# A change to a kernel

A Trainium2 kernel in raw Bass. Each change is traced through the code before it is run; then its result is given, and at the end why.

## The inputs

From the reference program:

~~~python
kernel_name = 'mk_decoder_postln_d1_seqx_r4_7a6ce6'
~~~

The reference program's inputs, by name, type and shape:

~~~text
x: float32 [4, 512, 256]
ctx_1024: float32 [4, 512, 256]
L0_attn_Wq: float32 [256, 256]
L0_attn_bq: float32 [256]
L0_attn_Wk: float32 [256, 256]
L0_attn_bk: float32 [256]
L0_attn_Wv: float32 [256, 256]
L0_attn_bv: float32 [256]
L0_attn_Wo: float32 [256, 256]
L0_attn_bo: float32 [256]
L0_xattn_Wq: float32 [256, 256]
L0_xattn_bq: float32 [256]
L0_xattn_Wk: float32 [256, 256]
L0_xattn_bk: float32 [256]
L0_xattn_Wv: float32 [256, 256]
L0_xattn_bv: float32 [256]
L0_xattn_Wo: float32 [256, 256]
L0_xattn_bo: float32 [256]
L0_ffn_gate_w: float32 [256, 8]
L0_ffn_gate_b: float32 [8]
L0_ffn_w1: float32 [8, 256, 1024]
L0_ffn_b1: float32 [8, 1024]
L0_ffn_w2: float32 [8, 1024, 256]
L0_ffn_b2: float32 [8, 256]
L0_ffn_ws1: float32 [256, 1024]
L0_ffn_bs1: float32 [1024]
L0_ffn_ws2: float32 [1024, 256]
L0_ffn_bs2: float32 [256]
~~~

## The kernel

This version passes the check below. Parts that the changes do not touch are left out, as marked.

~~~python
from contextlib import ExitStack
import concourse.bass as bass
from concourse import mybir
F = mybir.dt.float32
FR = mybir.dt.float32r
I32 = mybir.dt.int32
ACT = mybir.ActivationFunctionType
ALU = mybir.AluOpType
AX = mybir.AxisListType.X
P = 128
B, S, D = 4, 512, 256
T = B * S
NT = S // P
KD = D // P
E, HID = 8, 1024
NH = HID // P
# ... lines 17 to 22 stand in the diff
NEG = -3.0e38
EPS = 1e-5
# ... lines 25 to 29 left out
CHUNKS = T // CT
# ... lines 31 to 37 stand in the diff
PARTS = ((0, 0), (0, 1), (1, 0))
PAIRS = HALF // 2
STACK_DMAS = 3 + 2 * 3
# ... lines 41 to 43 left out
def build(nc, x_d, xT_d, cT_d, w_d, brow_d, bcol_d, gate_w_d, gate_b_d,
          w1_d, b1T_d, w2_d, b2_d, ws1_d, bs1T_d, ws2_d, bs2_d, out_d):
    ctx = ExitStack()
    with ctx:
        def sb(name, shape, dt=F, stack=ctx):
            return stack.enter_context(nc.sbuf_tensor(name, shape, dt))
# ... lines 50 to 52 left out
        k_rows = nc.dram_tensor("k_rows", (2, 2, P, S), F, kind="Internal").ap()
        q_rows = nc.dram_tensor("q_rows", (2, 2, P, S), F, kind="Internal").ap()
        pair_out = nc.dram_tensor("pair_out", (2 * T + SLOTS, D), F, kind="Internal").ap()
        X = sb("X", [P, B * NT, D])
        ident = sb("ident", [P, P])
# ... lines 58 to 60 left out
        bcol = sb("bcol", [P, 5, KD])
# ... lines 62 to 70 stand in the diff
        pad_end = sb("pad_end", [P, TILES, 2])
# ... lines 72 to 76 left out
        a_s = sb("a_s", [P, 2, KD, S], FR, att)
        c_s = sb("c_s", [P, 2, KD, S], FR, att)
        q_s = sb("q_s", [P, KD, 2, S], FR, att)
        k_s = sb("k_s", [P, KD, 2, S], FR, att)
# ... lines 81 to 83 left out
        aug = sb("aug", [P, NT, 4, HALF], FR, att)
        augT = sb("augT", [4 * HALF, S], FR, att)
        x_raw = sb("x_raw", [P, KD, S], F, att)
        c_raw = sb("c_raw", [P, KD, S], F, att)
        v_wait = c_raw[:, :, :].rearrange("p k t -> p (k t)").rearrange("p (n d) -> p n d", n=NT)
        res = sb("res", [P, 2, NT, D], F, att)
# ... lines 90 to 95 left out
        lgT = pT_flat[:, KD * S:KD * S + P]
# ... lines 97 to 108 left out
        oT = sb("oT", [P, 2, 2, S], F, turned)
# ... lines 110 to 112 left out
        q1_s = sb("q1_s", [P, 2, KD, S], FR, att)
        att.close()
        EW = 2 * KD * HID
        mo = ExitStack()
        ws = sb("ws", [P, EW], F, mo)
# ... lines 118 to 138 left out
        R = {n: sb("r_" + n, [P, B * NT, E], F, mo) for n in
             ("t0", "oh1", "oh2", "lg2", "mask", "c0", "c1", "pos")}
# ... lines 141 to 166 left out
        ps = ctx.enter_context(nc.psum_tensor("ps", [P, 8, 512], F))
# ... lines 168 to 182 left out
        k_away, q_away, stacked, stacked_late = ([sem(f"s_{n}{h}") for h in range(2)]
# ... lines 184 to 186 left out
        def mm3(pe, out, lhs, rhs, first=True, last=True, check=False):
            for n, (a, b) in enumerate(PARTS):
                m = nc.tensor.matmul(out, lhs(a), rhs(b), start=first and n == 0,
                                     stop=last and n == 2, skip_group_check=check)
            return m
        @block.sync
        def _(sp):
# ... lines 194 to 196 left out
            sp.dma_start(bcol[:, :, :].rearrange("p i k -> p (i k)"), bcol_d).then_inc(s["b_in"], 16)
            sp.dma_start(brow[:, :, :], brow_d.partition_broadcast(P)).then_inc(s["b_in"], 16)
            sp.dma_start(gate_w[:, :, :], gate_w_d.rearrange("(k p) e -> p k e", p=P)).then_inc(s["b_in"], 16)
            sp.dma_start(gate_b[:, :], gate_b_d.rearrange("(p o) -> p o", o=1)).then_inc(s["b_in"], 16)
# ... lines 201 to 206 left out
            sp.wait_ge(s["pad_set"], 4)
# ... lines 208 to 224 stand in the diff
                            r = 32 * sec + 16 * par
                            at = h * HALF + 2 * g0 + par
                            sp.dma_start(q_stack[r:r + 16, at:at + HALF // 2 - 1:2, :].bitcast(F),
                                         q_rows[h, part].rearrange("(g a p) t -> a p g t", g=PAIRS, a=2)
                                         [par][:, g0:g0 + PAIRS // 2, :]).then_inc(part_done[h], 16)
            def aug_rows(b, h):
                sp.wait_ge(s["augT_out"], 2 * b + h + 1)
                for r in range(4):
                    sp.dma_start(q_stack[96 + r:97 + r, h * HALF:(h + 1) * HALF, :].bitcast(F),
# ... lines 234 to 252 stand in the diff
                stack(b, 1)
                if not last:
# ... lines 255 to 269 stand in the diff
            sp.wait_ge(s["pad_out"], 32)
            sp.dma_start(b1T[:, 0:NH], bs1T_d).then_inc(s["eb_in"], 16)
            sp.dma_start(b1T[:, NH:], b1T_d).then_inc(s["eb_in"], 16)
# ... lines 273 to 315 left out
        def _(pool):
# ... lines 317 to 346 left out
            for i in range(4):
                pool.wait_ge(s["wsplit_hi"], i + 1)
                nc.gpsimd.tensor_tensor(W_s[1][:, i, 1, :, :], raw2[:, i, :, :],
                                        W_s[1][:, i, 0, :, :].bitcast(F), ALU.subtract).then_inc(s["wsplit"], 1)
# ... lines 351 to 359 left out
            pool.wait_ge(s["wsplit"], 4)
# ... lines 361 to 369 stand in the diff
                                        brow[:, 2:3, :].broadcast_to([P, NT, D]), ALU.add).then_inc(s["x_kept"], 1)
# ... lines 371 to 381 stand in the diff
                if not last:
                    split(a_s, x_raw, (("x_raw_in", 16 * b + 32), ("qk2_ps", 4 * b + 4)), "xa_hi", "xa_lo", b + 1)
                if not first:
                    pool.wait_ge(s["pv_done"], 8 * 2 * b)
                pool.wait_ge(s["v2_out"], 2 * b + 2)
                nc.gpsimd.tensor_tensor(v_aug[:, :, :, 0:DH], v_wait.rearrange("p n (h d) -> p n h d", d=DH),
                                        brow[:, 1:2, :].rearrange("p o (h d) -> p o h d", d=DH)
# ... lines 389 to 402 stand in the diff
            body(0, True, False)
# ... lines 404 to 411 stand in the diff
            nc.gpsimd.memset(ones[:, :], 1.0).then_inc(s["consts2"], 1)
# ... lines 413 to 475 left out
            for b in range(B):
                if b + 1 < B:
                    y = yl[:, b + 1, :, 0, :]
                    pool.wait_ge(yl_in[b + 1], 16)
                    nc.gpsimd.tensor_tensor(y, y, X[:, NT * (b + 1):NT * (b + 2), :], ALU.add).then_inc(s["f_x"], 1)
                pool.wait_ge(s["f_var"], b + 1)
                nc.gpsimd.tensor_tensor(rstd_f[:, b, :], var_f[:, b, :], half_pow[:, :], ALU.pow).then_inc(s["f_pow"], 1)
        @block.scalar
        def _(act):
            def copy(out, in_, name):
# ... lines 486 to 500 stand in the diff
                if g is not None:
# ... lines 502 to 521 left out
                    turned(3)
# ... lines 523 to 546 stand in the diff
                        w = 2 * P * len(side_blocks(i))
                        bank = 2 if a is None and u % 2 else 4
                        at = 2 * UNITS * c + 2 * u
                        act.wait_ge(s["b_ps"], at + 1)
                        if m >= 2:
                            act.wait_ge(s["pv_done"], 8 * c + m - 1)
                        nc.scalar.activation(pT[:, m % 2, u % 2, 0:2 * P], ps[:, bank, 256:512], ACT.Exp, scale=SCALE2)\
                            .then_inc(s["b_exp"], 1)
                        act.wait_ge(s["b_ps"], at + 2)
                        nc.scalar.activation(pT[:, m % 2, u % 2, 2 * P:2 * P + w], ps[:, bank + 1, 0:w], ACT.Exp,
                                             scale=SCALE2).then_inc(s["b_exp"], 1)
# ... lines 558 to 595 stand in the diff
                act.wait_ge(s["sxT_ps"], c + 1)
# ... lines 597 to 674 left out
        def _(dve):
            def lo_of(out, full, hi, name):
                nc.vector.tensor_tensor(out, full, hi.bitcast(F), ALU.subtract).then_inc(s[name], 1)
            def lo_of_bias(out, full, bias, hi, name):
                nc.vector.scalar_tensor_tensor(out=out, in0=full, scalar=bias, in1=hi.bitcast(F),
                                               op0=ALU.add, op1=ALU.subtract).then_inc(s[name], 1)
# ... lines 681 to 691 left out
            nc.vector.tensor_scalar(bcol[:, 0, :], bcol[:, 0, :], SCALE1, None, ALU.mult).then_inc(s["bq_set"], 1)
# ... lines 693 to 698 left out
            nc.vector.tensor_tensor(brow[:, 0, :], ps[:, 1, 0:D], brow[:, 0, :], ALU.add).then_inc(s["bvo"], 1)
            nc.vector.memset(k_stack[96:P, :, :].bitcast(F), 1.0).then_inc(s["k_ones"], 1)
            def norm_stat(n, slot, c=None):
# ... lines 702 to 738 stand in the diff
                    last = nc.vector.tensor_tensor(res[:, 1, 2 * j:2 * j + 2, :],
# ... lines 740 to 742 left out
            def residual1(b):
                dve.wait_ge(s["p1_den"], b + 1)
                for i in range(NT):
                    if i % 2 == 0:
                        dve.wait_ge(s["w1_ps"], 2 * b + i // 2 + 1)
                    last = nc.vector.scalar_tensor_tensor(
                        out=res[:, 0, i, :], in0=ps[:, i // 2, (i % 2) * D:(i % 2 + 1) * D], scalar=den[:, 1, i:i + 1],
                        in1=X[:, bass.ds(NT * b + i, 1), :].rearrange("p o d -> p (o d)"), op0=ALU.mult, op1=ALU.add)
# ... lines 751 to 764 stand in the diff
# ... lines 765 to 788 left out
                if n is not None:
# ... lines 790 to 795 left out
# ... lines 796 to 821 stand in the diff
            def half(a, c, h, ln=None):
                if a is not None:
                    for u in range(UNITS):
# ... lines 825 to 827 left out
                        dve.wait_ge(s["a_ps"], UNITS * a + u + 1)
                        nc.vector.tensor_reduce(mx[:, n, 2 * p:2 * p + 2, r0:r0 + nb],
                                                ps[:, 2 * (u % 2):2 * (u % 2) + 2, 0:nb * P].rearrange("p h (b k) -> p h b k", k=P),
                                                AX, ALU.max, negate=True).then_inc(s["a_red"], 1)
# ... lines 832 to 851 left out
            def combine(c, h):
                def part(k, lo, hi):
                    x = ps[:, 0:NT, :].rearrange("p n (c g j d) -> p n c (g j) d", c=2, g=2, j=4)
                    return x[:, :, k, :, lo:hi]
                l_loc = part(0, DH, DH + 1).rearrange("p n j o -> p n (j o)")
                l_side = part(1, DH, DH + 1).rearrange("p n j o -> p n (j o)")
                at = 6 * c
                k = [0]
                def link(ins):
                    k[0] += 1
                    ins.then_inc(s["cb_step"], 1)
                    dve.wait_ge(s["cb_step"], at + k[0])
                dve.wait_ge(s["w_exp"], c + 1)
                dve.wait_ge(s["cb_ps"], c + 1)
                nc.vector.reciprocal(cw[:, 3, :, :], l_loc)
                link(nc.vector.tensor_tensor(cw[:, 0, :, :], wloc[:, :, :], l_loc, ALU.mult))
                link(nc.vector.tensor_tensor(cw[:, 1, :, :], cw[:, 0, :, :], l_side, ALU.add))
                link(nc.vector.reciprocal(cw[:, 2, :, :], cw[:, 1, :, :]))
                link(nc.vector.tensor_tensor(cw[:, 0, :, :], wloc[:, :, :], cw[:, 2, :, :], ALU.mult))
                nc.vector.tensor_tensor(cmb[:, :, :, :], part(1, 0, DH),
                                        cw[:, 2, :, :].unsqueeze(3).broadcast_to([P, NT, HALF, DH]), ALU.mult)
                link(nc.vector.tensor_tensor(cw[:, 1, :, :], cw[:, 0, :, :], cw[:, 3, :, :], ALU.add))
                av = attn[:, :, h * P:(h + 1) * P].rearrange("p n (j d) -> p n j d", d=DH)
                link(nc.vector.tensor_tensor(av, part(0, 0, DH),
                                             cw[:, 1, :, :].unsqueeze(3).broadcast_to([P, NT, HALF, DH]), ALU.mult))
                nc.vector.tensor_tensor(av, av, cmb[:, :, :, :], ALU.add).then_inc(s["cb_out"], 1)
# ... lines 878 to 896 stand in the diff
# ... lines 897 to 901 left out
            half(None, 2 * B - 1, 1)
            glue_and_attention1(B - 1, None, 2 * B - 1)
# ... lines 904 to 911 stand in the diff
# ... lines 912 to 1061 left out
        def _(pe):
            def keep_clock(n, w=None, bank=5):
                w = W_s[1][:, 0, 0, :, :].rearrange("p k n -> p (k n)") if w is None else w
                for _ in range(n):
                    nc.tensor.matmul(ps[:, bank, :], w[:, 0:P], w, start=True, stop=True)
            def turn(bank, src, name):
                for n in range(NT):
                    for k in range(KD):
                        m = nc.tensor.transpose(ps[:, bank + k, n * P:(n + 1) * P], src(n)[:, k * P:(k + 1) * P], ident[:, :])
# ... lines 1071 to 1090 stand in the diff
                        for i in range(KD):
# ... lines 1092 to 1096 left out
                        for k in range(KD):
                            m = nc.tensor.matmul(ps[:, 1, 0:D], bcol[:, 2, k:k + 1].broadcast_to([P, P]),
                                                 raw1[:, 3, k, :], start=k == 0, stop=k == KD - 1)
# ... lines 1100 to 1110 stand in the diff
                    if isinstance(n, int) and n == 0:
# ... lines 1112 to 1118 left out
                if n is not None:
                    pe.wait_ge(s["qk1_lo"], 4 * n + 4)
# ... lines 1121 to 1153 left out
                pe.wait_ge(s["ln_res"], done)
            def gate_logits(g, bank):
                pe.wait_ge(s["g_out"], g + 1)
                for k in range(KD):
                    for n in range(NT):
                        m = nc.tensor.matmul(ps[32 * n:32 * n + E, bank, 0:P], gate_w[:, k, :], x2T[:, k, n * P:(n + 1) * P],
                                             start=k == 0, stop=k == KD - 1, skip_group_check=True)
                m.then_inc(s["lg_ps"], 1)
            def gates(g, bank):
                pe.wait_ge(s["lg_out"], g + 1)
# ... lines 1164 to 1206 stand in the diff
                    if i == 0 and (full or g):
                        pe.wait_ge(s["oc_out"], 2 * c + g)
# ... lines 1209 to 1213 left out
                def pv_sides(m):
                    g, i = m // NT, m % NT
                    sides = side_blocks(i)
                    pe.wait_ge(s["b_exp"], 2 * (UNITS * c + 2 * m + 2))
# ... lines 1218 to 1230 left out
                for u in range(UNITS):
# ... lines 1232 to 1246 left out
                    if c is not None:
                        g, i, p = u // 8, (u // 2) % NT, hc * (HALF // 2) + 2 * (u // 8) + u % 2
                        bank = 2 if a is None and u % 2 else 4
                        old = u - 1 if a is not None else u - 2
                        waits = old >= 0 or (a is not None and full)
                        if waits:
                            pe.wait_ge(s["b_exp"], 2 * (UNITS * c + old) + 1)
# ... lines 1254 to 1258 left out
                        if waits:
                            pe.wait_ge(s["b_exp"], 2 * (UNITS * c + old) + 2)
                        w = 2 * len(sides) * P
                        nc.tensor.matmul(ps[:, bank + 1, 0:w].rearrange("p (h n q) -> p h n q", h=2, q=P),
# ... lines 1263 to 1318 stand in the diff
            gates(B - 1, 4)
# ... lines 1320 to 1485 left out
~~~

## The check

Each version is built for the chip and then run in the instruction-level simulator with its race detector on. The run must end, and the outputs must be finite and agree with the reference within bounds. A version can fail by a data race, a semaphore race, a deadlock, NaN or inf, wrong values, a read of memory that it has not written, or a refusal by the build. The simulator fills memory that was never written with NaN and refuses most reads of bytes that still belong to an earlier tile.

## Change 1, to the kernel above

~~~diff
--- before.py
+++ after.py
@@ -17,6 +17,7 @@
 HEADS, DH = 16, 16
 HALF = HEADS // 2
 PT_BANK = (0, 1, 4, 5)
+QK_BANK = (6, 4, 7, 5)
 UNITS = 16
 SCALE1 = 1.0 / 16.0
 SCALE2 = 0.25
@@ -31,7 +32,6 @@
 EARLY = 4
 WARM = 24
 WARM_B = 16
-WARM_Q = 10
 WARM_G = 5
 WARM_E = 20
 ROW = D + 2
@@ -62,9 +62,9 @@
         logits = sb("logits", [P, B * NT, E])
         half_pow = sb("half_pow", [P, NT])
         stats = sb("stats", [P, NT, 6])
-        mv = sb("mv", [P, NT, 2])
-        rstd = sb("rstd", [P, NT])
-        var_eps = sb("var_eps", [P, NT])
+        mv = sb("mv", [P, 2, NT, 2])
+        rstd = sb("rstd", [P, 2, NT])
+        var_eps = sb("var_eps", [P, 2, NT])
         gate_w = sb("gate_w", [P, KD, E])
         gate_b = sb("gate_b", [P, 1])
         pad_no = sb("pad_no", [P, TILES], I32)
@@ -208,17 +208,20 @@
             sp.dma_start(slot_rows[:, 0:D].rearrange("(i p) d -> p i d", p=P),
                          attn[:, 0:1, :].broadcast_to([P, TILES, D])).then_inc(s["pad_out"], 16)
             sp.dma_start(slot_rows[:, D:].rearrange("(i p) d -> p i d", p=P), pad_end[:, :, :]).then_inc(s["pad_out"], 16)
-            def rows_away(b, h):
-                sp.wait_ge(s["qk2_lo"], 4 * b + 2 * h + 1)
-                sp.dma_start(k_rows[h].rearrange("l p t -> p l t"), k_s[:, h, :, :].bitcast(F)).then_inc(k_away[h], 16)
-                sp.wait_ge(s["qk2_lo"], 4 * b + 2 * h + 2)
-                sp.dma_start(q_rows[h].rearrange("l p t -> p l t"), q_s[:, h, :, :].bitcast(F)).then_inc(q_away[h], 16)
+            def rows_away(b, h, rows, src, away, j):
+                for part, ready in enumerate(("qk2_hi", "qk2_lo")):
+                    sp.wait_ge(s[ready], 4 * b + 2 * h + j)
+                    sp.dma_start(rows[h, part], src[:, h, part, :].bitcast(F)).then_inc(away[h], 16)
+            def keys_away(b, h):
+                rows_away(b, h, k_rows, k_s, k_away, 1)
+            def queries_away(b, h):
+                rows_away(b, h, q_rows, q_s, q_away, 2)
             def stack(b, h):
-                sp.wait_ge(k_away[h], 16 * b + 16)
-                for sec, part in enumerate((0, 1, 0)):
+                sp.wait_ge(k_away[h], 32 * b + 32)
+                for sec, part in ((0, 0), (2, 0), (1, 1)):
                     sp.dma_start(k_stack[32 * sec:32 * sec + 32, h * PAIRS:(h + 1) * PAIRS, :].bitcast(F),
                                  k_rows[h, part].rearrange("(g p) t -> p g t", g=PAIRS)).then_inc(stacked[h], 16)
-                sp.wait_ge(q_away[h], 16 * b + 16)
+                sp.wait_ge(q_away[h], 32 * b + 32)
                 for part_done, g0 in ((stacked, 0), (stacked_late, PAIRS // 2)):
                     for par in range(2):
                         for sec, part in enumerate((0, 0, 1)):
@@ -234,19 +237,23 @@
                                  augT[r * HALF:(r + 1) * HALF, :].bitcast(F)).then_inc(s["aug_in"], 16)
             def body(b, first, last):
                 nb = (b + 1) % B
-                if not first:
-                    sp.wait_ge(stacked[1], 16 * STACK_DMAS * b)
-                rows_away(b, 0)
                 if first:
                     sp.wait_ge(s["masks"], 1)
                 else:
                     sp.wait_ge(s["b_ps"], 2 * UNITS * (2 * b - 1))
                 stack(b, 0)
-                rows_away(b, 1)
+                keys_away(b, 1)
+                queries_away(b, 1)
                 if not last:
                     sp.wait_ge(s["xa_lo"], b + 1)
                     sp.dma_start(x_raw[:, :, :], xT_d[:, bass.ts(nb, S)].rearrange("(k p) t -> p k t", p=P))\
                         .then_inc(s["x_raw_in"], 16)
+                else:
+                    sp.wait_ge(s["w1_ps"], 2 * B)
+                    sp.dma_start(ws[:, 0:KD * HID].rearrange("p (k n) -> p k n", k=KD),
+                                 ws1_d.rearrange("(k p) n -> p k n", p=P)).then_inc(s["ws_in"], 16)
+                    sp.dma_start(ws[:, KD * HID:].rearrange("p (k n) -> p k n", k=NH),
+                                 ws2_d.rearrange("(k p) n -> p k n", p=P)).then_inc(s["ws_in"], 16)
                 aug_rows(b, 0)
                 if not first:
                     sp.wait_ge(s["b_ps"], 2 * UNITS * (2 * b))
@@ -255,15 +262,15 @@
                     sp.wait_ge(s["v_set"], b + 1)
                     sp.dma_start(c_raw[:, :, :], cT_d[:, bass.ts(nb, S)].rearrange("(k p) t -> p k t", p=P))\
                         .then_inc(s["c_raw_in"], 16)
+                    keys_away(b + 1, 0)
                 aug_rows(b, 1)
+                if not last:
+                    queries_away(b + 1, 0)
+            keys_away(0, 0)
+            queries_away(0, 0)
             body(0, True, False)
             with sp.Fori(1, B - 1) as b:
                 body(b, False, False)
-            sp.wait_ge(s["w1_ps"], 2 * B)
-            sp.dma_start(ws[:, 0:KD * HID].rearrange("p (k n) -> p k n", k=KD),
-                         ws1_d.rearrange("(k p) n -> p k n", p=P)).then_inc(s["ws_in"], 16)
-            sp.dma_start(ws[:, KD * HID:].rearrange("p (k n) -> p k n", k=NH),
-                         ws2_d.rearrange("(k p) n -> p k n", p=P)).then_inc(s["ws_in"], 16)
             body(B - 1, False, True)
             sp.wait_ge(s["lgT_out"], B)
             sp.wait_ge(s["x_kept"], 2 * B)
@@ -361,9 +368,9 @@
             nc.gpsimd.memset(v_aug[:, :, :, :], 0.0).then_inc(s["masks"], 1)
             pool.wait_ge(s["masks"], 3)
             nc.gpsimd.memset(v_aug[:, :, :, DH:DH + 1], 1.0).then_inc(s["masks"], 1)
-            def norm_pow(c):
+            def norm_pow(c, slot):
                 pool.wait_ge(s["ln_step"], 3 * c + 3)
-                nc.gpsimd.tensor_tensor(rstd[:, :], var_eps[:, :], half_pow[:, :], ALU.pow).then_inc(s["ln_pow"], 1)
+                nc.gpsimd.tensor_tensor(rstd[:, slot, :], var_eps[:, slot, :], half_pow[:, :], ALU.pow).then_inc(s["ln_pow"], 1)
             def keep_x1(b):
                 pool.wait_ge(s["x1_out"], b + 1)
                 nc.gpsimd.tensor_tensor(X[:, bass.ts(b, NT), :], res[:, 0, :, :],
@@ -371,11 +378,12 @@
             def norm_x2(g, c):
                 pool.wait_ge(s["ln_pow"], c + 1)
                 rows = res[:, 1, :, :]
-                nc.gpsimd.tensor_tensor(rows, rows, mv[:, :, 0:1].broadcast_to([P, NT, D]), ALU.subtract)\
+                nc.gpsimd.tensor_tensor(rows, rows, mv[:, 1, :, 0:1].broadcast_to([P, NT, D]), ALU.subtract)\
                     .then_inc(s["x2_sub"], 1)
                 pool.wait_ge(s["x2_sub"], g + 1)
-                nc.gpsimd.tensor_tensor(rows, rows, rstd[:, :].unsqueeze(2).broadcast_to([P, NT, D]), ALU.mult)\
+                nc.gpsimd.tensor_tensor(rows, rows, rstd[:, 1, :].unsqueeze(2).broadcast_to([P, NT, D]), ALU.mult)\
                     .then_inc(s["x2_out"], 1)
+            def keep_x2(g):
                 pool.wait_ge(s["x2_out"], g + 1)
                 nc.gpsimd.tensor_copy(X[:, bass.ts(g, NT), :], res[:, 1, :, :]).then_inc(s["x_kept"], 1)
             def body(b, first, last):
@@ -389,14 +397,18 @@
                                         .broadcast_to([P, NT, HEADS, DH]), ALU.add)\
                     .then_inc(s["v_set"], 1)
                 if not last:
-                    norm_pow(1 if first else 2 * b)
-                    keep_x1(b + 1)
                     split(c_s, c_raw, (("w1_ps", 2 * b + 4), ("c_raw_in", 16 * b + 32)), "ctx_hi", "ctx_lo", b + 1)
                 if not first:
-                    c = 2 * b if last else 2 * b + 1
-                    norm_pow(c)
-                    norm_x2(b - 1, c)
-            norm_pow(0)
+                    norm_pow(2 * b, 1)
+                    norm_x2(b - 1, 2 * b)
+                if not last:
+                    norm_pow(1 if first else 2 * b + 1, 0)
+                pool.wait_ge(s["aug_ready"], 2 * b + 2)
+                if not last:
+                    keep_x1(b + 1)
+                if not first:
+                    keep_x2(b - 1)
+            norm_pow(0, 0)
             split(c_s, c_raw, (("w1_ps", 2), ("c_raw_in", 16)), "ctx_hi", "ctx_lo", 0)
             keep_x1(0)
             pool.wait_ge(s["masks"], 4)
@@ -404,8 +416,9 @@
             with pool.Fori(1, B - 1) as b:
                 body(b, False, False)
             body(B - 1, False, True)
-            norm_pow(2 * B - 1)
+            norm_pow(2 * B - 1, 1)
             norm_x2(B - 1, 2 * B - 1)
+            keep_x2(B - 1)
             pool.wait_ge(s["lgT_out"], B)
             pool.wait_ge(s["x_kept"], 2 * B)
             nc.gpsimd.memset(upper[:, :], 1.0).then_inc(s["consts2"], 1)
@@ -486,15 +499,27 @@
                 nc.scalar.activation(out, in_, ACT.Copy).then_inc(s[name], 1)
             def copy_bias(out, in_, bias, name):
                 nc.scalar.activation(out, in_, ACT.Identity, bias=bias).then_inc(s[name], 1)
-            def glue_and_attention1(g, n):
+            def aug_rows(a, free):
+                if free:
+                    act.wait_ge(s["aug_in"], 64 * a)
+                act.wait_ge(s["augT_ps"], a + 1)
+                copy(augT[:, :], ps[0:4 * HALF, 3, :], "augT_out")
+            def glue_and_attention1(g, n, a, free):
+                def projected(j):
+                    act.wait_ge(s["qk1_ps"], 4 * n + j + 1)
+                    copy_bias((c_s, q1_s)[j // 2][:, 0, j % 2, :], ps[:, 4 + j, :],
+                              bcol[:, 1 - j // 2, j % 2:j % 2 + 1], "qk1_hi")
+                if n is not None:
+                    projected(0)
+                    projected(1)
+                if a is not None:
+                    aug_rows(a, free)
                 if g is not None:
                     act.wait_ge(s["cb_out"], 2 * g + 1)
                     local_weight(2 * g + 1, 1)
                 if n is not None:
-                    for j in range(4):
-                        act.wait_ge(s["qk1_ps"], 4 * n + j + 1)
-                        copy_bias((q1_s, c_s)[j // 2][:, 0, j % 2, :], ps[:, 4 + j, :],
-                                  bcol[:, j // 2, j % 2:j % 2 + 1], "qk1_hi")
+                    projected(2)
+                    projected(3)
                     for j in range(2):
                         act.wait_ge(s["v1_ps"], 2 * n + j + 1)
                         copy(v_s[:, 0, 2 * j:2 * j + 2, :], ps[:, j, :].rearrange("p (n d) -> p n d", n=2), "v1_hi")
@@ -523,24 +548,39 @@
             def gate_rows(g, bank):
                 act.wait_ge(s["g_ps"], g + 1)
                 copy(x2T, ps[:, bank:bank + 2, :], "g_out")
-            def project2(b, first, g):
+            def gate_logits(g, bank):
+                act.wait_ge(s["lg_ps"], g + 1)
+                copy_bias(lgT, ps[:, bank, 0:P], gate_b[:, 0:1], "lg_out")
+            def project2(b, c, g):
+                def projected(j):
+                    dst, blk = (k_s, q_s)[j % 2], j // 2
+                    act.wait_ge(s["qk2_ps"], 4 * b + j + 1)
+                    copy_bias(dst[:, blk, 0, :], ps[:, QK_BANK[j], :], bcol[:, 4 - j % 2, blk:blk + 1], "qk2_hi")
                 act.wait_ge(s["x1_ps"], b + 1)
                 copy(a_s[:, 0, :, :], ps[:, 4:6, :], "x1_hi")
-                if not first:
+                if g is not None:
+                    gate_rows(g, 0)
+                if c is not None:
                     for h in range(2):
-                        act.wait_ge(k_away[h], 16 * b)
-                        act.wait_ge(q_away[h], 16 * b)
-                for j, (dst, blk) in enumerate(((k_s, 0), (q_s, 0), (k_s, 1), (q_s, 1))):
-                    act.wait_ge(s["qk2_ps"], 4 * b + j + 1)
-                    copy_bias(dst[:, blk, 0, :], ps[:, 7 - j % 2, :], bcol[:, 4 - j % 2, blk:blk + 1], "qk2_hi")
-                    if j == 1:
-                        act.wait_ge(s["ctx_lo"], b + 1)
-                        for i in range(2):
-                            act.wait_ge(s["v2_ps"], 2 * b + i + 1)
-                            copy(v_wait[:, 2 * i:2 * i + 2, :], ps[:, 4 + i, :].rearrange("p (n d) -> p n d", n=2), "v2_out")
-                    if j == 2 and g is not None:
-                        gate_rows(g, 4)
-            def half(a, c, free):
+                        act.wait_ge(k_away[h], 32 * b)
+                        act.wait_ge(q_away[h], 32 * b)
+                projected(0)
+                if c is not None:
+                    aug_rows(c + 1, True)
+                projected(1)
+                if c is not None:
+                    if g is not None:
+                        act.wait_ge(s["cb_out"], c)
+                    local_weight(c, 0)
+                if g is not None:
+                    gate_logits(g, 4)
+                projected(2)
+                projected(3)
+                act.wait_ge(s["ctx_lo"], b + 1)
+                for i in range(2):
+                    act.wait_ge(s["v2_ps"], 2 * b + i + 1)
+                    copy(v_wait[:, 2 * i:2 * i + 2, :], ps[:, 6 + i, :].rearrange("p (n d) -> p n d", n=2), "v2_out")
+            def half(a, c):
                 if c is not None:
                     for u in range(UNITS):
                         m, i = u // 2, (u // 2) % NT
@@ -558,38 +598,35 @@
                         if u == 9:
                             out_local(c, 0)
                     out_local(c, 1)
-                if a is not None:
-                    if free:
-                        act.wait_ge(s["aug_in"], 64 * a)
-                    act.wait_ge(s["augT_ps"], a + 1)
-                    copy(augT[:, :], ps[0:4 * HALF, 2, :], "augT_out")
             def out_local(c, g):
                 act.wait_ge(s["pv_done"], 8 * c + 4 * g + 4)
                 copy(oT[:, g, 0, :], ps[:, 6, :], "oc_out")
             def local_weight(c, h):
                 nc.scalar.activation(wloc[:, :, :], dloc[:, h, :, :], ACT.Exp, scale=-SCALE2).then_inc(s["w_exp"], 1)
             def body(b, first, last):
-                half(2 * b, None if first else 2 * b - 1, not first)
-                glue_and_attention1(None if first else b - 1, None if last else b + 1)
-                half(2 * b + 1, 2 * b, True)
-                if not first:
+                half(2 * b, None if first else 2 * b - 1)
+                glue_and_attention1(None if first else b - 1, None if last else b + 1, 2 * b, not first)
+                half(2 * b + 1, 2 * b)
+                if not last:
+                    project2(b + 1, 2 * b, None if first else b - 1)
+                else:
+                    gate_rows(b - 1, 0)
+                    aug_rows(2 * b + 1, True)
                     act.wait_ge(s["cb_out"], 2 * b)
-                local_weight(2 * b, 0)
-                if not last:
-                    project2(b + 1, False, None if first else b - 1)
-                else:
-                    gate_rows(b - 1, 4)
+                    local_weight(2 * b, 0)
+                    gate_logits(b - 1, 4)
             act.wait_ge(s["b_in"], 64)
             act.wait_ge(s["bq_set"], 1)
-            glue_and_attention1(None, 0)
-            project2(0, True, None)
+            glue_and_attention1(None, 0, None, False)
+            project2(0, None, None)
             body(0, True, False)
             with act.Fori(1, B - 1) as b:
                 body(b, False, False)
             body(B - 1, False, True)
-            half(None, 2 * B - 1, True)
-            glue_and_attention1(B - 1, None)
+            half(None, 2 * B - 1)
+            glue_and_attention1(B - 1, None, None, False)
             gate_rows(B - 1, 2)
+            gate_logits(B - 1, 4)
             def x_rows(c):
                 nc.scalar.activation(xs[:, :, :], X[:, bass.ds(2 * c, 2), :], ACT.Copy).then_inc(s["sx_out"], 1)
             def x_turned(c, first=False):
@@ -702,37 +739,35 @@
                 last = nc.vector.bn_stats(stats[:, n, :], res[:, slot, n, :])
                 if c is not None:
                     last.then_inc(s["ln_step"], 1)
-            def norm_var(c):
+            def norm_var(c, slot):
                 at = 3 * c
                 dve.wait_ge(s["ln_step"], at + 1)
-                nc.vector.memset(var_eps[:, :], 0.0)
+                nc.vector.memset(var_eps[:, slot, :], 0.0)
                 for n in range(NT):
-                    last = nc.vector.bn_aggr(mv[:, n, :], stats[:, n, :])
+                    last = nc.vector.bn_aggr(mv[:, slot, n, :], stats[:, n, :])
                 last.then_inc(s["ln_step"], 1)
                 dve.wait_ge(s["ln_step"], at + 2)
-                nc.vector.tensor_scalar(var_eps[:, :], mv[:, :, 1], EPS, None, ALU.add).then_inc(s["ln_step"], 1)
+                nc.vector.tensor_scalar(var_eps[:, slot, :], mv[:, slot, :, 1], EPS, None, ALU.add).then_inc(s["ln_step"], 1)
             def norm_x1(n, c):
                 if n == 0:
                     dve.wait_ge(s["ln_pow"], c + 1)
-                last = nc.vector.tensor_scalar(res[:, 0, n, :], res[:, 0, n, :], mv[:, n, 0:1], rstd[:, n:n + 1],
+                last = nc.vector.tensor_scalar(res[:, 0, n, :], res[:, 0, n, :], mv[:, 0, n, 0:1], rstd[:, 0, n:n + 1],
                                                ALU.subtract, ALU.mult)
                 if n == NT - 1:
                     last.then_inc(s["x1_out"], 1)
-            def norms(u, c1, c2, done):
+            def norms(u, c2, c1, done):
                 if u == 0:
                     dve.wait_ge(s["ln_res"], done)
-                stats1, var1, rows1 = ((0, 1, 2, 3), 4, (6, 7, 8, 10)) if c1 is not None else ((), None, ())
-                stats2, var2 = (((5, 11, 12, 13), 14) if c1 is not None else ((0, 1, 2, 3), 4)) if c2 is not None else ((), None)
-                if u in stats1:
-                    norm_stat(stats1.index(u), 0, c1 if u == stats1[-1] else None)
-                if u in stats2:
-                    norm_stat(stats2.index(u), 1, c2 if u == stats2[-1] else None)
-                if u == var1:
-                    norm_var(c1)
-                if u == var2:
-                    norm_var(c2)
-                if u in rows1:
-                    norm_x1(rows1.index(u), c1)
+                if c2 is not None and u < NT:
+                    norm_stat(u, 1, c2 if u == NT - 1 else None)
+                if c2 is not None and u == NT:
+                    norm_var(c2, 1)
+                if c1 is not None and 5 <= u < 5 + NT:
+                    norm_stat(u - 5, 0, c1 if u == 4 + NT else None)
+                if c1 is not None and u == 10:
+                    norm_var(c1, 0)
+                if c1 is not None and 12 <= u < 12 + NT:
+                    norm_x1(u - 12, c1)
             def residual2(b):
                 for j in range(2):
                     dve.wait_ge(s["w2_ps"], 2 * b + j + 1)
@@ -751,14 +786,19 @@
                 last.then_inc(s["ln_res"], 1)
             def glue_and_attention1(g, n, kept):
                 first = isinstance(n, int) and n == 0
+                def projected(j):
+                    dve.wait_ge(s["qk1_hi"], 4 * n + j + 1)
+                    t = (c_s, q1_s)[j // 2]
+                    lo_of_bias(t[:, 1, j % 2, :], ps[:, 4 + j, :], bcol[:, 1 - j // 2, j % 2:j % 2 + 1],
+                               t[:, 0, j % 2, :], "qk1_lo")
+                if n is not None:
+                    projected(0)
+                    projected(1)
                 if g is not None:
                     combine(2 * g + 1, 1)
                 if n is not None:
-                    for j in range(4):
-                        dve.wait_ge(s["qk1_hi"], 4 * n + j + 1)
-                        t = (q1_s, c_s)[j // 2]
-                        lo_of_bias(t[:, 1, j % 2, :], ps[:, 4 + j, :], bcol[:, j // 2, j % 2:j % 2 + 1],
-                                   t[:, 0, j % 2, :], "qk1_lo")
+                    projected(2)
+                    projected(3)
                     for j in range(2):
                         dve.wait_ge(s["v1_hi"], 2 * n + j + 1)
                         lo_of(v_s[:, 1, 2 * j:2 * j + 2, :], ps[:, j, :].rearrange("p (n d) -> p n d", n=2),
@@ -796,26 +836,28 @@
                     else:
                         dve.wait_ge(s["x_kept"], kept)
                     residual1(n)
-            def gate_logits(g, bank):
-                dve.wait_ge(s["lg_ps"], g + 1)
-                nc.vector.tensor_scalar(lgT, ps[:, bank, 0:P], gate_b[:, 0:1], None, ALU.add).then_inc(s["lg_out"], 1)
             def gates(b, bank):
                 dve.wait_ge(s["lgT_ps"], b + 1)
                 nc.vector.tensor_copy(logits[:, bass.ts(b, NT), :],
                                       ps[:, bank, P:2 * P].rearrange("p (n e) -> p n e", e=32)[:, :, 0:E]).then_inc(s["lgT_out"], 1)
             def project2(b, g, c):
+                def projected(j):
+                    t, blk = (k_s, q_s)[j % 2], j // 2
+                    dve.wait_ge(s["qk2_hi"], 4 * b + j + 1)
+                    lo_of_bias(t[:, blk, 1, :], ps[:, QK_BANK[j], :], bcol[:, 4 - j % 2, blk:blk + 1], t[:, blk, 0, :],
+                               "qk2_lo")
                 dve.wait_ge(s["x1_hi"], b + 1)
                 lo_of(a_s[:, 1, :, :], ps[:, 4:6, :], a_s[:, 0, :, :], "x1_lo")
-                for j, (t, blk) in enumerate(((k_s, 0), (q_s, 0), (k_s, 1), (q_s, 1))):
-                    dve.wait_ge(s["qk2_hi"], 4 * b + j + 1)
-                    lo_of_bias(t[:, blk, 1, :], ps[:, 7 - j % 2, :], bcol[:, 4 - j % 2, blk:blk + 1], t[:, blk, 0, :], "qk2_lo")
-                    if j == 1 and c is not None:
-                        if g is None:
-                            dve.wait_ge(s["pad_out"], 32)
-                        combine(c, 0)
+                projected(0)
+                projected(1)
+                if c is not None:
+                    if g is None:
+                        dve.wait_ge(s["pad_out"], 32)
+                    combine(c, 0)
                 if g is not None:
-                    gate_logits(g, 7)
-                    gates(g, 7)
+                    gates(g, 4)
+                projected(2)
+                projected(3)
             def out_cross(c, g):
                 dve.wait_ge(s["pv_done"], 8 * c + 4 * g + 4)
                 nc.vector.tensor_copy(oT[:, g, 1, :], ps[:, 7, :]).then_inc(s["os_out"], 1)
@@ -878,19 +920,18 @@
             def body(b, first, last):
                 half(2 * b, None if first else 2 * b - 1, 0)
                 glue_and_attention1(None if first else b - 1, None if last else b + 1, 1 if first else 2 * b)
-                half(2 * b + 1, 2 * b, 1, (1, None, 2) if first else (None, 2 * b, 2 * b + 1) if last
+                half(2 * b + 1, 2 * b, 1, (None, 1, 2) if first else (2 * b, None, 2 * b + 1) if last
                      else (2 * b, 2 * b + 1, 2 * b + 2))
                 if not last:
                     project2(b + 1, None if first else b - 1, 2 * b)
                 else:
                     combine(2 * b, 0)
-                    gate_logits(b - 1, 7)
-                    gates(b - 1, 7)
+                    gates(b - 1, 4)
             glue_and_attention1(None, 0, None)
             dve.wait_ge(s["ln_res"], 1)
             for n in range(NT):
                 norm_stat(n, 0, 0 if n == NT - 1 else None)
-            norm_var(0)
+            norm_var(0, 0)
             for n in range(NT):
                 norm_x1(n, 0)
             project2(0, None, None)
@@ -904,8 +945,7 @@
             dve.wait_ge(s["ln_res"], 2 * B)
             for n in range(NT):
                 norm_stat(n, 1, 2 * B - 1 if n == NT - 1 else None)
-            norm_var(2 * B - 1)
-            gate_logits(B - 1, 4)
+            norm_var(2 * B - 1, 1)
             gates(B - 1, 4)
             k = [0]
             def link(ins):
@@ -1071,20 +1111,27 @@
                 m.then_inc(s[name], 1)
             def rows_of_res(slot):
                 return lambda n: res[:, slot, n, :]
-            def rows_of(bank, src, w, i, name):
-                for n in range(NT):
+            def rows_of(bank, src, w, i, name, half=None):
+                for n in range(NT) if half is None else range(2 * half, 2 * half + 2):
                     for k in range(KD):
                         m = mm3(pe, ps[:, bank + n // 2, (n % 2) * D:(n % 2 + 1) * D],
                                 lambda l: src[:, l, k, n * P:(n + 1) * P], lambda l: w[:, i, l, k, :],
                                 k == 0, k == KD - 1)
                     if n % 2:
                         m.then_inc(s[name], 1)
-            def glue_and_attention1(g, n, done):
+            def aug_rows(a):
+                pe.wait_ge(s["aug_ready"], a + 1)
+                for n in range(NT):
+                    m = nc.tensor.transpose(ps[0:4 * HALF, 3, n * P:(n + 1) * P],
+                                            aug[:, n, :, :].rearrange("p r h -> p (r h)").bitcast(F), ident[:, :])
+                m.then_inc(s["augT_ps"], 1)
+            def glue_and_attention1(g, n, a, c, done):
                 w = W_s[0]
-                if g is not None:
-                    turn_out(2 * g + 1)
-                    if n is None:
-                        keep_clock(WARM)
+                def projected(j):
+                    for k in range(KD):
+                        m = mm3(pe, ps[:, 4 + j, :], lambda l: w[:, 1 - j // 2, l, k, (j % 2) * P:(j % 2 + 1) * P],
+                                lambda l: a_s[:, l, k, :], k == 0, k == KD - 1)
+                    m.then_inc(s["qk1_ps"], 1)
                 if n is not None:
                     if isinstance(n, int) and n == 0:
                         pe.wait_ge(s["w1_in"], 64)
@@ -1100,11 +1147,20 @@
                         m.then_inc(s["bvo_ps"], 1)
                         pe.wait_ge(s["w1_lo"], 2)
                     pe.wait_ge(s["xa_lo"], n + 1)
-                    for j in range(4):
-                        for k in range(KD):
-                            m = mm3(pe, ps[:, 4 + j, :], lambda l: w[:, j // 2, l, k, (j % 2) * P:(j % 2 + 1) * P],
-                                    lambda l: a_s[:, l, k, :], k == 0, k == KD - 1)
-                        m.then_inc(s["qk1_ps"], 1)
+                    projected(0)
+                    projected(1)
+                if a is not None:
+                    aug_rows(a)
+                if c is not None:
+                    turn_out(c, a)
+                    if n is None:
+                        keep_clock(WARM)
+                if n is not None:
+                    if c is not None:
+                        pe.wait_ge(s["oc_out"], 2 * c + 2)
+                        pe.wait_ge(s["os_out"], 2 * c + 2)
+                    projected(2)
+                    projected(3)
                 if g is not None:
                     pe.wait_ge(s["cb_out"], 2 * g + 2)
                 if n is not None:
@@ -1164,43 +1220,48 @@
                 nc.tensor.transpose(ps[:, bank, P:2 * P], lgT, ident[:, :]).then_inc(s["lgT_ps"], 1)
             def project2(b, c, g):
                 w = W_s[1]
+                def projected(j):
+                    src, blk = (c_s, a_s)[j % 2], j // 2
+                    for k in range(KD):
+                        m = mm3(pe, ps[:, QK_BANK[j], :], lambda l: w[:, 1 - j % 2, l, k, blk * P:(blk + 1) * P],
+                                lambda l: src[:, l, k, :], k == 0, k == KD - 1)
+                    m.then_inc(s["qk2_ps"], 1)
                 if c is None:
                     pe.wait_ge(s["wsplit"], 4)
-                else:
-                    pe.wait_ge(s["oc_out"], 2 * c + 2)
-                    pe.wait_ge(s["os_out"], 2 * c + 2)
                 pe.wait_ge(s["x1_out"], b + 1)
                 turn(4, rows_of_res(0), "x1_ps")
-                for j, blk in enumerate((0, 0, 1, 1)):
-                    if j == 0:
-                        pe.wait_ge(s["ctx_lo"], b + 1)
-                    if j == 1:
-                        pe.wait_ge(s["x1_lo"], b + 1)
-                    if j >= 2:
-                        pe.wait_ge(s["qk2_lo"], 4 * b + j - 1)
-                    src = (c_s, a_s)[j % 2]
-                    for k in range(KD):
-                        m = mm3(pe, ps[:, 7 - j % 2, :], lambda l: w[:, 1 - j % 2, l, k, blk * P:(blk + 1) * P],
-                                lambda l: src[:, l, k, :], k == 0, k == KD - 1)
-                    m.then_inc(s["qk2_ps"], 1)
-                    if j == 1:
-                        if c is not None:
-                            pe.wait_ge(s["augT_out"], c + 2)
-                            turn_out(c)
-                        rows_of(4, c_s, w, 2, "v2_ps")
-                    if j == 2:
-                        pe.wait_ge(s["v2_out"], 2 * b + 2)
-                        if g is not None:
-                            pe.wait_ge(s["x2_out"], g + 1)
-                            turn(4, rows_of_res(1), "g_ps")
                 if g is not None:
-                    pe.wait_ge(s["qk2_lo"], 4 * b + 3)
-                    gate_logits(g, 7)
-                keep_clock(WARM if c is None else WARM_Q)
+                    pe.wait_ge(s["a_red"], UNITS * (c + 2))
+                    pe.wait_ge(s["x2_out"], g + 1)
+                    turn(0, rows_of_res(1), "g_ps")
+                pe.wait_ge(s["ctx_lo"], b + 1)
+                if c is not None:
+                    pe.wait_ge(s["oc_out"], 2 * c + 2)
+                projected(0)
+                if c is not None:
+                    aug_rows(c + 1)
+                pe.wait_ge(s["x1_lo"], b + 1)
+                projected(1)
+                if c is not None:
+                    if g is not None:
+                        pe.wait_ge(s["g_out"], g + 1)
+                    turn_out(c, c + 1)
                 if g is not None:
-                    gates(g, 7)
+                    pe.wait_ge(s["qk2_lo"], 4 * b + 2)
+                    gate_logits(g, 4)
+                projected(2)
+                if g is not None:
+                    gates(g, 4)
+                projected(3)
+                for i in range(2):
+                    pe.wait_ge(s["qk2_lo"], 4 * b + 1 + 2 * i)
+                    rows_of(6, c_s, w, 2, "v2_ps", i)
+                if c is None:
+                    keep_clock(WARM, bank=0)
                 pe.wait_ge(s["qk2_lo"], 4 * b + 4)
-            def half(b, a, c, ha, hc, full):
+                if g is not None:
+                    pe.wait_ge(s["lgT_out"], g + 1)
+            def half(b, a, c, ha, hc, full, v2=None):
                 def pv_local(m):
                     g, i = m // NT, m % NT
                     pe.wait_ge(s["b_exp"], 2 * (UNITS * c + 2 * m + 2) - 1)
@@ -1263,56 +1324,54 @@
                                          k_stack[0:98, p, i * P:(i + 1) * P],
                                          qv[0:98, :, :].rearrange("p h (n q) -> p h n q", q=P)[:, :, sides[0]:sides[-1] + 1:2, :],
                                          start=True, stop=True).then_inc(s["b_ps"], 1)
+                        if u == 2 and v2 is not None:
+                            pe.wait_ge(s["v2_out"], v2)
                         if u >= 2:
                             (pv_local, pv_sides)[u % 2](u // 2 - 1)
                 if c is not None:
                     pv_local(UNITS // 2 - 1)
                     pv_sides(UNITS // 2 - 1)
-                if a is not None:
-                    pe.wait_ge(s["aug_ready"], a + 1)
-                    for n in range(NT):
-                        m = nc.tensor.transpose(ps[0:4 * HALF, 2, n * P:(n + 1) * P],
-                                                aug[:, n, :, :].rearrange("p r h -> p (r h)").bitcast(F), ident[:, :])
-                    m.then_inc(s["augT_ps"], 1)
-            def turn_out(c):
+            def turn_out(c, a):
                 pe.wait_ge(s["oc_out"], 2 * c + 2)
                 pe.wait_ge(s["os_out"], 2 * c + 2)
                 for n in range(NT):
+                    if n == NT - 1 and a is not None:
+                        pe.wait_ge(s["augT_out"], a + 1)
                     for k in range(2):
                         for g in range(2):
                             m = nc.tensor.transpose(ps[:, n, (2 * k + g) * P:(2 * k + g + 1) * P],
                                                     oT[:, g, k, n * P:(n + 1) * P], ident[:, :])
                 m.then_inc(s["cb_ps"], 1)
             def body(b, first, last):
-                half(b, 2 * b, None if first else 2 * b - 1, 0, 1, not first)
-                pe.wait_ge(s["augT_out"], 2 * b + 1)
-                glue_and_attention1(None if first else b - 1, None if last else b + 1,
+                half(b, 2 * b, None if first else 2 * b - 1, 0, 1, not first, 2 * b + 2)
+                if first:
+                    pe.wait_ge(s["v2_out"], 2)
+                glue_and_attention1(None if first else b - 1, None if last else b + 1, 2 * b, None if first else 2 * b - 1,
                                     2 if first else 2 * b + 1 if last else 2 * b + 2)
                 pe.wait_ge(s["v_set"], b + 1)
                 half(b, 2 * b + 1, 2 * b, 1, 0, not first)
                 if not last:
                     project2(b + 1, 2 * b, None if first else b - 1)
                 else:
-                    pe.wait_ge(s["oc_out"], 4 * b + 2)
-                    pe.wait_ge(s["os_out"], 4 * b + 2)
-                    pe.wait_ge(s["augT_out"], 2 * b + 2)
-                    turn_out(2 * b)
+                    pe.wait_ge(s["a_red"], UNITS * (2 * b + 2))
                     pe.wait_ge(s["x2_out"], b)
-                    turn(4, rows_of_res(1), "g_ps")
-                    keep_clock(WARM_B, bank=6)
-                    gate_logits(b - 1, 7)
-                    keep_clock(WARM_G, bank=6)
-                    gates(b - 1, 7)
+                    turn(0, rows_of_res(1), "g_ps")
+                    aug_rows(2 * b + 1)
+                    pe.wait_ge(s["g_out"], b)
+                    turn_out(2 * b, 2 * b + 1)
+                    gate_logits(b - 1, 4)
+                    keep_clock(WARM_B)
+                    gates(b - 1, 4)
                     pe.wait_ge(s["lgT_out"], b)
                 pe.wait_ge(s["cb_out"], 2 * b + 1)
-            glue_and_attention1(None, 0, 1)
+            glue_and_attention1(None, 0, None, None, 1)
             project2(0, None, None)
             body(0, True, False)
             with pe.Fori(1, B - 1) as b:
                 body(b, False, False)
             body(B - 1, False, True)
             half(None, None, 2 * B - 1, 0, 1, True)
-            glue_and_attention1(B - 1, None, 2 * B)
+            glue_and_attention1(B - 1, None, None, 2 * B - 1, 2 * B)
             pe.wait_ge(s["x2_out"], B)
             turn(2, rows_of_res(1), "g_ps")
             gate_logits(B - 1, 4)
~~~

### Trace

1. Hunks in order.
 - Constants: `QK_BANK = (6, 4, 7, 5)` is added and `WARM_Q` dropped. `mv`, `rstd`, `var_eps` gain a slot axis.
 - SP: hi and lo rows leave in separate DMAs (`k_away`/`q_away` reach 32 per batch). `keys_away(b+1,0)` and `queries_away(b+1,0)` move into body b. The `stacked[1]` wait goes, and the `ws` load moves into the last body.
 - Pool: norms take slots, `keep_x2` is split off, an `aug_ready` wait is added, and the `c_s` split moves before the norms.
 - ACT: `aug_rows` moves into glue and project2, `gate_logits` moves here from DVE, `c_s` is produced before `q1_s`, and v2 uses banks 6/7.
 - DVE: norms run c2 then c1; projections are split around `combine`.
 - PE: augT goes to bank 3, x2 turns to 0/1, logits to 4, v2 to 6/7.

2. Does the removed `stacked[1]` wait leave `k_rows[1]` overwritten while `stack(b-1,1)` reads it? `keys_away(b,1)` waits `qk2_hi >= 4b+3`. For b=1 that is 7, from ACT in `project2(1)`, after PE ended `half(0, 1, 0, 1, 0, ...)`. That half has ha=1. Its operand and wait lines are left out, but `a_red` reduces scores of half 1, which need stack 1 of batch 0. Thus PE had to see `stacked[1]` and `stacked_late[1]` before projecting. The chain stack, PE, ACT, SP orders the overwrite, as far as the printed lines show.

3. `k_rows[0]`: `keys_away(b+1,0)` follows `qk2_hi >= 4b+5`, likewise after the halves that consumed stack 0 of batch b. Counts: two DMAs of 16 per batch and h give 32(b+1), and `stack` waits `32*b+32`. ACT waits `32*b` for both h before it rewrites `k_s`/`q_s`; batch b's own away DMAs need ACT's new output, so no later increment can fill that wait.

4. SP deadlock? In body 0, `keys_away(1,0)` stands before `aug_rows(0,1)`. It needs PE `projected(0)` of `project2(1)`, which needs `ctx_lo >= 2`. Pool's split needs `c_raw_in` 32, issued just before, and `w1_ps` 4 from glue. Then `aug_rows(0,1)` needs `augT_out` 2, from ACT after `projected(0)`; ACT's `aug_in >= 64` was issued by `aug_rows(0,0)`. `queries_away(1,0)` needs `qk2_lo` 6, and DVE does `projected(1)` before `combine`. No cycle. A middle trip b=2 has the same order: `stack(2,0)` needs `b_ps` 96, covering c=0..2, finished in body 1.

5. Pool order: body b now splits `c_s` before `norm_pow`. Its waits are `w1_ps` 2b+4 and `c_raw_in` 16b+32, which depend on glue and on SP's `stack(b,1)`, none on the norms of `half(2b+1)`. DVE waits `ln_pow` only at u=12. `aug_ready` 2b+2 comes after DVE's half and precedes only the keeps. `x_kept`: 1 before body 0, 2 after it, 2b on entry to body b, which is what `kept` asks; the end gives 2B.

6. Norm counts: body 0 does c=1, body b does 2b then 2b+1, last 2B-2, tail 2B-1. Pool follows the same order with the same slots. `stats` is rewritten at u=5, after `bn_aggr` at u=4 and its `ln_step` wait. Is slot 1 of `var_eps` cleared in the tail while Pool still reads c=2B-2? DVE `gates(b-1, 4)` needs `lgT_ps`, which needs PE's `x2_out` wait, after that pow. This also covers `mv` slot 1 and rows of `res` slot 1.

7. Banks in `project2(b+1)`, c=2b. x1 turns to 4/5. Turning x2 to 0/1 waits `a_red` 16(c+2), all units of a=2b+1. Bank 6 waits `oc_out` 2c+2. Bank 3 follows `aug_ready`. Bank 4 (`projected(1)`) waits `x1_lo`. `turn_out` over 0..3 waits `g_out` for 0/1 and `augT_out` a+1 for n=3. Logits in 4 wait `qk2_lo` 4b'+2 for batch b'=b+1. Bank 7 waits `os_out` inside `turn_out`. v2 in 6 and 7 waits `qk2_lo` counts 1 and 3, exactly j=0 and j=2. The end waits `qk2_lo` +4 and `lgT_out`. Every reader is covered.

8. v2 readers of 6/7: the next half writes them from u=2 on, preceded by `pe.wait_ge(s["v2_out"], v2)`. In body 0, c is None and that line never runs, but `if first: pe.wait_ge(s["v2_out"], 2)` stands before glue's banks 6/7.

9. In body 0 glue, bank 3 holds augT and the old `augT_out` wait is gone, with no `turn_out` to replace it. Later attention may use bank 3. PE waits `qk1_lo >= 4n+4`; ACT issues `projected(2)` after `aug_rows` and in FIFO order, so that count implies the bank 3 copy ended.

10. `q1_s` may share bytes with `oT` (the closing line is left out; both are 8 KiB). PE runs `projected(2)` after `turn_out`, matmuls complete in program order, and ACT writes `q1_s` only after that `qk1_ps`. Later oT copies wait `pv_done` of the next half. `c_s` written first: its v2 readers preceded `qk1_ps` on PE.

11. Weights and biases: `1 - j // 2` pairs `c_s` with index 1 and `q1_s` with 0, as formerly. In project2 `4 - j % 2` and `1 - j % 2` keep the old pairs. `local_weight(c,0)` follows ACT's `aug_rows(c+1)` and `cb_out` c, so `dloc` and `wloc` are ordered.

12. Logits on ACT: Identity with a [P,1] bias from PSUM to SBUF is legal for ScalarE, and `b_in` 64 covers `gate_b`. Rows not written by the logits hold earlier finite bank 4 data. Each n has its own quadrant, and the PSUM page of the Trainium skill says clearing acts per bank and quadrant, so starts at k=0 do not disturb one another. `lgT` lies over `pT`; pv readers finished before `g_ps`.

13. Last body: bank 4 follows the final `b_exp` waits, `g_out` b precedes `turn_out`, `lgT_out` and `cb_out` close it. The `ws` load keeps `w1_ps` 2B and is only later.

14. No fault was found. The riskiest access is the `k_rows[1]`/`q_rows[1]` overwrite; it closes by the `rows_away` wait `sp.wait_ge(s[ready], 4 * b + 2 * h + j)` through PE's half with ha=1, whose stack wait is unprinted. The forecast is a pass.

Verdict before the run: it passes the check (chance of passing: 79 in 100).

### Result

The version passed the check. It also gave the right result on a Trainium2 chip.

## Why change 1 passed

A near version failed with a data race:

~~~text
RaceCondition: Single-core race (core 0)
WRITE(q1_s) without proper synchronization with prior op READ(oT) which is PE instruction #751, but this WRITE is only synchronized with PE instructions through #740.
Prior Instruction I-4840 :  PE Matmult wait:S[s_os_out]>=R[PE_tmp_4836] out=[dt.float32@ps_set:[[4096, 128], [1, 128]]] in=[dt.float32@ident_set:[[128, 128], [1, 128]], dt.float32@oT_set:[[2048, 128], [1, 128]]] start_tensor_calc=True stop_tensor_calc=True is_transpose=True tile_size=(128, 128) tile_position=(0, 0) 
[cut]
~~~

From that version to this one:

~~~diff
--- before.py
+++ after.py
@@ -508,6 +508,6 @@
                 def projected(j):
                     act.wait_ge(s["qk1_ps"], 4 * n + j + 1)
-                    copy_bias((q1_s, c_s)[j // 2][:, 0, j % 2, :], ps[:, 4 + j, :],
-                              bcol[:, j // 2, j % 2:j % 2 + 1], "qk1_hi")
+                    copy_bias((c_s, q1_s)[j // 2][:, 0, j % 2, :], ps[:, 4 + j, :],
+                              bcol[:, 1 - j // 2, j % 2:j % 2 + 1], "qk1_hi")
                 if n is not None:
                     projected(0)
@@ -789,6 +789,6 @@
                 def projected(j):
                     dve.wait_ge(s["qk1_hi"], 4 * n + j + 1)
-                    t = (q1_s, c_s)[j // 2]
-                    lo_of_bias(t[:, 1, j % 2, :], ps[:, 4 + j, :], bcol[:, j // 2, j % 2:j % 2 + 1],
+                    t = (c_s, q1_s)[j // 2]
+                    lo_of_bias(t[:, 1, j % 2, :], ps[:, 4 + j, :], bcol[:, 1 - j // 2, j % 2:j % 2 + 1],
                                t[:, 0, j % 2, :], "qk1_lo")
                 if n is not None:
@@ -1130,5 +1130,5 @@
                 def projected(j):
                     for k in range(KD):
-                        m = mm3(pe, ps[:, 4 + j, :], lambda l: w[:, j // 2, l, k, (j % 2) * P:(j % 2 + 1) * P],
+                        m = mm3(pe, ps[:, 4 + j, :], lambda l: w[:, 1 - j // 2, l, k, (j % 2) * P:(j % 2 + 1) * P],
                                 lambda l: a_s[:, l, k, :], k == 0, k == KD - 1)
                     m.then_inc(s["qk1_ps"], 1)
~~~

The tightest place is the write of `q1_s` in `glue_and_attention1`. The message shows that `q1_s` lies over bytes of `oT`, which `turn_out` still reads. PE issues `projected(0)`, `projected(1)`, `aug_rows(a)`, `turn_out(c, a)`, then `projected(2)` and `projected(3)`.

In the near version `(q1_s, c_s)[j // 2]` made j = 0 the first write of `q1_s`. ACT had waited only for `qk1_ps` 4n+1. One `projected` is 2 x 3 = 6 matmuls and `aug_rows` is 4 transposes. If #740 ends `projected(0)`, then 6 + 4 + 1 more gives #751, the first transpose of `turn_out`. That matches the message's `oT` read with the `s_os_out` wait, though which matmul #740 is remains an inference.

Here `(c_s, q1_s)[j // 2]` sends j = 0, 1 to `c_s`. The first `q1_s` write waits for `qk1_ps` 4n+3, which a matmul issued after `turn_out` raises. The Trainium skill's TensorE page states that matmuls start and complete in program order, so the reads are over. The low part follows through `qk1_hi`. `1 - j // 2` on PE, ACT and DVE keeps weights and biases paired with the destination. The deciding order is in the code; the overlap is in the message.

The trace in hindsight. The forecast was right. Step 10 decided it: it suspected the `q1_s` and `oT` overlap, gave both as 8 KiB (2 x 2 x 512 x 4 = 8192 bytes), and closed it by the order of `projected(2)` after `turn_out`. The near version's message confirms the overlap, which step 10 could only suppose because the closing line is left out.

One sub-claim goes too far. Step 6 says that the `x2_out` wait also covers the rows of `res` slot 1, but `keep_x2` reads those rows after `x2_out` is raised, and only its `x_kept` increment marks that read as done. The tail passes `2 * B - 1` as `kept`, the count that includes that copy, though a wait on it before `residual2` is not among the printed lines. Step 14 ranked `k_rows[1]` and `q_rows[1]` as riskiest, while the near run failed at `q1_s`. Step 2 rested on unprinted stack waits in PE's half, and step 5 on an unprinted `aug_ready` increment; the pass settles both for the simulator.

To carry over. When a projection is moved ahead of the transposes that read a buffer sharing bytes with its destination, check that its evacuation waits for a semaphore count that proves the last of those reads complete, such as one raised by that read itself or by a PE matmul issued after it.
